# Masked graph attention followed by a hyperbolic mean aggregation over the adjacency

A Trainium2 kernel in raw Bass, and a series of changes to it. Each change is traced through the code, then its result is given.

The inputs have N = 4096 points and D = 256 features, so T = 32, HT = 16 and NG = 8. A value read from `fast` selects one of two branches for the attention layer, in which tensor forms the products, scalar the exponentials with their partial sums, and vector the maxima and the totals; the result `x1` is stored to `x1_scratch`. The second layer multiplies transposed adjacency chunks, split into high and low parts, with scaled points. Vector and scalar then compute a scale per point in `FINISH_PARTS`, handing steps to each other through `s_f` and `s_fa`, for the first 24 tiles inside the last chunks and for the rest afterwards. The sync queue reads `x1` back into `x1_all`, counted on `s_x1_all`; gpsimd adds it to the first 24 tiles of `res`, vector to the last eight, and sync stores each group of four tiles.

## The inputs

The reference program's inputs, by name, type and shape:

~~~text
x: float32 [4096, 256]
adj: float32 [4096, 4096]
L0_gnn_ptr: int32 [33]
L0_gnn_Wq: float32 [256, 256]
L0_gnn_bq: float32 [256]
L0_gnn_Wk: float32 [256, 256]
L0_gnn_bk: float32 [256]
L0_gnn_Wv: float32 [256, 256]
L0_gnn_bv: float32 [256]
L1_gnn_W: float32 [256, 256]
~~~

## The kernel

This version passes the check below. Parts that the changes do not touch are left out, as marked.

~~~python
import math
import concourse.bass as bass
from concourse import mybir
from contextlib import ExitStack
from dataclasses import dataclass
F32 = mybir.dt.float32
BF16 = mybir.dt.bfloat16
F32R = mybir.dt.float32r
I32 = mybir.dt.int32
ALU = mybir.AluOpType
ACT = mybir.ActivationFunctionType
AX = mybir.AxisListType
P = 128
LN_EPS = 1e-5
FAR = -1.0e6
EPS = 1e-10
CLIP = 1.0 - 1e-7
FURTHEST = math.atanh(1.0 - 2.0 ** -23)
TINY_ARG = 0.25
PUSHED_OUT = 1.0e30
UPPER_BANK = (5, 0)
POINT_FUNCTIONS = [(ACT.Sqrt, "squares", "roots"), (ACT.Ln, 5, 5), (ACT.Tanh, 3, 3)]
FINISH_FUNCTIONS = [(ACT.Sqrt, "squares", "roots"), (ACT.Ln, 5, 5), (ACT.Tanh, 1, 3)]
FINISH_CHUNKS = (1, 2, 4)
FIRST_BATCH = 24
@dataclass
class Step:
    n: object
    m: object
    par: int
    mp: int
    def plus(self, d):
        over = (self.par + d) // 2
        return Step(self.n + d, self.m + over, (self.par + d) % 2, (self.mp + over) % 2)
    def tile(self, half):
        return self.m + half * self.par
def step_at(n):
    return Step(n, n // 2, n % 2, (n // 2) % 2)
def graph_layers_kernel(nc, x, adj, ptr, Wq, bq, Wk, bk, Wv, bv, W, out):
    N, D = x.shape
    T = N // P
    HT = T // 2
    KD = D // P
    CH = 512
    BPC = CH // P
    NG = N // CH
    HALF = N // 2
    HC = HALF // CH
    NPTR = ptr.shape[0]
    QD = 4
    RB = P // QD
    QC = N // QD
    NQ = 4
    CC = QC // NQ
    KB = CC // RB
    PAIRS = HT // 2
    EARLY = PAIRS - 2
    XW = D + 2
    HALFWAY = HT // 2
    FIRST_CHUNKS = [(t, q) for q in range(NQ) for t in range(2)]
    HALF_SCALE = 0.5 / float(D) ** 0.5
    x_g = x.rearrange("(g j p) d -> g p j d", p=P, j=BPC)
    x_halves = x.rearrange("(h s p) d -> s p h d", p=P, h=2)
    adj_t = adj.rearrange("(t p) n -> t p n", p=P)
    adj_q = adj.rearrange("(t s r) (a f) -> t s a r f", s=QD, r=RB, a=QD)
    out_g = out.rearrange("(g j p) d -> g p j d", p=P, j=BPC)
    ctx = ExitStack()
    with ctx:
        def sb(name, shape, dt=F32):
            return ctx.enter_context(nc.sbuf_tensor(name, shape, dt))
        def sem(name):
            return ctx.enter_context(nc.semaphore(name))
        x1_dram = nc.dram_tensor("x1_scratch", [N, XW], F32, kind="Internal").ap()
        x1_pairs = x1_dram.rearrange("(i j p) d -> i p j d", j=2, p=P)[:, :, :, 0:D]
        x1_halves = x1_dram.rearrange("(h s p) d -> s p h d", p=P, h=2)
        x1_norms = x1_dram.rearrange("(a m u c) d -> a m c u d", a=QD, m=PAIRS, u=QD)
        w1 = sb("w1", [P, KD, D])
        bqk = sb("bqk", [P, 2, KD])
        junk = sb("junk", [P, 4, D], BF16)
        ident = sb("ident", [P, P])
        ident_b = sb("ident_b", [P, P], BF16)
        ones_b = sb("ones_b", [P, P], BF16)
        graph_col = sb("graph_col", [P, T])
        row_no = sb("row_no", [P, T])
        row_no_i = sb("row_no_i", [P, T], I32)
        ptr_i = sb("ptr_i", [P, NPTR], I32)
        ptr_f = sb("ptr_f", [P, NPTR])
        in_upper = sb("in_upper", [P, NPTR])
        below_end = sb("below_end", [P, NPTR])
# ... lines 90 to 107 left out
        mean_sq = sb("mean_sq", [P, 3, T])
        roots = sb("roots", [P, 3, T])
        alpha = sb("alpha", [P, T])
        v = [sb(f"v{i}", [P, T]) for i in range(9)]
        rec = sb("rec", [P, T])
# ... lines 113 to 122 left out
        def place(name, shape, where, offset=0, dt=F32):
            return nc.alloc_sbuf_tensor_at(name, shape, dt, offset=region[where] + offset)
# ... lines 125 to 132 left out
        def place_small(name, shape, dt=F32):
            words = 1
            for n in shape[1:]:
                words *= n
            first = next(small)
            for _ in range(-(-words // P) - 1):
                next(small)
            return place(name, shape, "small", first, dt)
# ... lines 141 to 165 left out
        wT_lo = place("wT_lo", [P, 3, KD, D], "small", 0, F32R)
        adjL = place("adjL", [P, 2, N], "adjL")
        adjU = place("adjU", [P, N], "adjU")
        scores = place("scores", [P, 2, HALF], "scores")
        mask_c = place("mask_c", [P, CH], "scores")
        factor_c = place("factor_c", [P, CH], "scores", CH * 4)
        near_c = place("near_c", [P, CH], "scores", 2 * CH * 4)
        X_hi = place("X_hi", [P, T, XW], "keys", 0, F32R)
        X_lo = place("X_lo", [P, T, XW], "keys", T * XW * 4, F32R)
        adjT_hi = [place(f"adjT_hi{i}", [P, KB, P], "scores", i * KB * P * 4, F32R) for i in range(4)]
        adjT_lo = [place(f"adjT_lo{i}", [P, KB, P], "keys", 2 * T * XW * 4 + i * KB * P * 4, F32R) for i in range(3)]
        adjT_lo.append(place("adjT_lo3", [P, KB, P], "graph", 0, F32R))
        res = place("res", [P, T, XW], "adjU")
        turned_2 = place("turned_2", [P, KB * P], "small", 47 * P * 4)
        x1_all = place("x1_all", [P, T, D], "qx")
        x1_all_2 = x1_all[:, :, :].rearrange("p (i j) d -> p i j d", j=2)
        qx_v = qx[:, :, :].rearrange("p (g j) c -> p g j c", j=BPC)
        quarters = lambda a: a.rearrange("p (u m) -> p u m", u=QD)
        EARLY_COLS = (slice(None), slice(None), slice(0, EARLY))
        LAST_COLS = (slice(None), slice(None), slice(EARLY, PAIRS))
        msq_slots = quarters(point_sq[:, 2])
        qx_slots = qx[:, :, :].rearrange("p (u m) c -> p u m c", u=QD)
        norms_slots = norms_in[:, :, :].rearrange("p (u m) w -> p u m w", u=QD)
        val_v = values[:, :, :].rearrange("p (g j) d -> p g j d", j=BPC)
        keysL_t = keysL[:, :, :].rearrange("p k (t c) -> p k t c", c=P)
        graph_t = graph_row[:, :].rearrange("p (t c) -> p t c", c=P)
        adjL_t = adjL[:, :, :].rearrange("p a (t c) -> p a t c", c=P)
        adjL_q = adjL[:, :, :].rearrange("p a (s f) -> p a s f", s=QD)
        def psum(name, banks):
            return ctx.enter_context(nc.psum_tensor(name, [P, banks * CH], F32))
        bank0, bank12, bank34, bank5, bank67 = (
# ... lines 197 to 260 left out
        g_mask = sem("general_exp_masked")
        s_f = sem("factor_step")
        s_fa = sem("factor_function")
        s_msq = sem("squares_of_pair_kept")
# ... lines 265 to 276 left out
        d_scaled = sem("mean_scaled")
        s_x1_all = sem("x1_back")
        s_out_first = sem("first_out_groups_ready")
        s_out = sem("last_out_groups_ready")
        s_stored = sem("out_stored")
        def wait(eng, s, value):
            if not isinstance(value, int) or value > 0:
                eng.wait_ge(s, value)
        def always(eng):
            eng.wait_ge(s_ident, 3)
        def steps(eng, step):
            for n in range(4):
                step(step_at(n))
            with eng.Fori(1, HT // 4 - 1) as i:
                for j in range(4):
                    step(Step(4 * i + j, 2 * i + j // 2, j % 2, j // 2))
            for n in range(HT - 4, HT):
                step(step_at(n))
        def mean_tiles(eng, step):
            with eng.Fori(1, T // 2 - 2) as i:
                for par in range(2):
                    step(2 * i + par, par)
            for t in range(T - 4, T):
                step(t, t % 2)
        def is_step(s, value):
            n = s.n if isinstance(s, Step) else s
            return isinstance(n, int) and n == value
        def after(s, value):
            n = s.n if isinstance(s, Step) else s
            return not isinstance(n, int) or n > value
        def place_of(t, q):
            return FIRST_CHUNKS.index((t, q)) if isinstance(t, int) and t < 2 else NQ * t + q
        def n_slot(n, q):
            return n % 4 if isinstance(n, int) else q
        def turns(s):
            return 16 * (s.n // 2 + 1) if isinstance(s.n, int) else s.n * 8 - 8 * s.par + 16
        block = ctx.enter_context(nc.Block())
        @block.sync
        def _(sp):
# ... lines 316 to 326 left out
            def x_group(g, par):
                sp.wait_ge(s_hT_ps, g - 1)
                sp.dma_start(xin[:, par], x_g[g]).then_inc(s_xin[par], 16)
# ... lines 330 to 332 left out
            def x_pair(s):
                wait(sp, s_x1, 2 * s.n - 2)
                sp.dma_start(xt[:, s.par], x_halves[s.tile(HALFWAY)]).then_inc(s_xt[s.par], 16)
            def x1_store(s):
                sp.wait_ge(s_csq, s.n + 1)
                sp.dma_start(x1_halves[s.tile(HALFWAY)], x1[:, :, :]).then_inc(s_x1_out, 16)
            def norms_back(m, stored):
                sp.wait_ge(s_x1_out, 16 * stored)
                back = s_norms if not isinstance(m, int) or m < EARLY else s_norms_last
                with nc.allow_non_contiguous_dma(reason="two words of each point"):
                    for a in range(QD):
                        sp.dma_start(norms_slots[a * RB:(a + 1) * RB, :, m, :], x1_norms[a, m, :, :, D:D + 2])\
                          .then_inc(back, 16)
            def mean_adj(t, par):
                for i in range(QD):
                    sp.dma_start(adjL_q[:, par, i], adj_q[t, i]).then_inc(d_adj[par], 16)
            sp.wait_ge(s_fast, 1)
            flag = sp.value_load(fast[0:1, 0:1], min_val=0, max_val=1)
            with sp.If(flag > 0):
# ... lines 352 to 355 left out
                def step(s):
                    nxt = s.plus(1)
                    if not is_step(s, HT - 1):
                        sp.wait_ge(s_qk_used, (HC + 1) * s.n + HC)
                        sp.dma_start(adjU[:, HALF:N], adj_t[nxt.tile(HALFWAY) + HT][:, HALF:N]).then_inc(s_window, 16)
                        wait(sp, s_expL, s.n)
                        sp.dma_start(adjL[:, nxt.par], adj_t[nxt.tile(HALFWAY)]).then_inc(s_adjL[nxt.par], 16)
# ... lines 363 to 365 left out
                    if not is_step(s, HT - 1):
                        sp.wait_ge(s_expB, s.n + 1)
                        sp.sem_inc(s_sync_seen, 1)
                        sp.dma_start(adjU[:, 0:HALF], adj_t[nxt.tile(HALFWAY) + HT][:, 0:HALF]).then_inc(s_beside, 16)
# ... lines 370 to 380 left out
            with sp.Else():
                sp.wait_ge(s_v_ps, 2 * NG)
                def pair(s):
                    x_pair(s)
                    for slot in range(2):
                        wait(sp, s_pT_ps, (2 * s.n + slot) * NG)
                        sp.dma_start(adjL[:, 0], adj_t[s.tile(HALFWAY) + HT * slot]).then_inc(g_adj, 16)
                    x1_store(s)
                steps(sp, pair)
                for m in range(PAIRS):
                    norms_back(m, HT)
                sp.wait_ge(s_mx, HT)
                mean_adj(0, 0)
                mean_adj(1, 1)
            def mean_adj_next(t, par):
                sp.wait_ge(d_turned, place_of(t, NQ - 1) + 1)
                mean_adj(t + 2, par)
            sp.wait_ge(s_x1_out, 16 * HT)
            sp.wait_ge(s_lo, T)
            def x1_back(i):
                sp.dma_start(x1_all_2[:, i], x1_pairs[i]).then_inc(s_x1_all, 16)
            for t in range(2):
                mean_adj_next(t, t)
                x1_back(t)
            with sp.Fori(1, HT - 1) as i:
                for par in range(2):
                    mean_adj_next(2 * i + par, par)
                x1_back(i + 1)
            for g in range(NG):
                if g * BPC < FIRST_BATCH:
                    sp.wait_ge(s_out_first, g + 1)
                else:
                    sp.wait_ge(s_out, g + 1 - FIRST_BATCH // BPC)
                sp.dma_start(out_g[g], res[:, g * BPC:(g + 1) * BPC, 0:D]).then_inc(s_stored, 16)
            sp.wait_ge(s_stored, 16 * NG)
        @block.gpsimd
        def _(pool):
            pool.iota(row_no_i[:, :], pattern=[[P, T]], base=0, channel_multiplier=1).then_inc(s_rows, 1)
            pool.memset(ident[:, :], 0.0).then_inc(s_ident, 1)
            pool.memset(ones_b[:, :], 1.0).then_inc(s_ident, 1)
            pool.wait_ge(s_ident, 2)
            pool.affine_select(out=ident[:, :], in_=ident[:, :], compare_op=ALU.not_equal, fill=1.0, base=0,
                               pattern=[[-1, P]], channel_multiplier=1).then_inc(s_ident, 1)
            pool.wait_ge(s_kq, 2 * KD * NG // 2 + KD)
            pool.wait_ge(s_fast, 1)
            flag = pool.value_load(fast[0:1, 0:1], min_val=0, max_val=1)
            def stage(t):
                always(pool)
                pool.tensor_copy(q_hi[:, :, :].rearrange("p k c -> p (k c)"), qx[:, t, 0:D])
                pool.drain()
                pool.tensor_tensor(q_lo[:, :, :].rearrange("p k c -> p (k c)"), qx[:, t, 0:D],
                                   q_hi[:, :, :].rearrange("p k c -> p (k c)").bitcast(F32), ALU.subtract)\
                    .then_inc(s_q, 1)
            def stage_low(t):
                always(pool)
                pool.tensor_copy(q_low[:, :, :].rearrange("p k c -> p (k c)"), qx[:, t, 0:D]).then_inc(s_q, 1)
            with pool.If(flag > 0):
                def stage_pair(s):
                    wait(pool, s_qk, (HC + 1) * s.n)
                    stage(s.tile(HALFWAY) + HT)
                    stage_low(s.tile(HALFWAY))
                def step(s):
                    if not is_step(s, HT - 1):
                        stage_pair(s.plus(1))
                    pool.wait_ge(s_own, s.n + 1)
                    always(pool)
                    pool.tensor_tensor(own[:, s.par, :], own[:, s.par, :], same[:, s.par, :], ALU.mult)\
                        .then_inc(s_own_m, 1)
                stage_pair(step_at(0))
                pool.wait_ge(s_kq, 2 * KD * NG)
                steps(pool, step)
            with pool.Else():
                def pair(s):
                    for slot in range(2):
                        wait(pool, g_qk, NG * (2 * s.n + slot))
                        stage(s.tile(HALFWAY) + HT * slot)
                        stage_low(s.tile(HALFWAY) + HT * slot)
                steps(pool, pair)
            pool.wait_ge(s_x1_all, 16 * HT)
            for t in range(FIRST_BATCH):
                pool.wait_ge(d_scaled, t + 1)
                last = pool.tensor_tensor(res[:, t, 0:D], res[:, t, 0:D], x1_all[:, t, :], ALU.add)
                if t % BPC == BPC - 1:
                    last.then_inc(s_out_first, 1)
        @block.tensor
        def _(pe):
            pe.wait_ge(s_ident, 3)
            pe.wait_ge(s_w, 16 * 3)
            for n in range(3):
                for h in range(KD):
                    for k in range(KD):
                        last = pe.transpose(bank[2 + n][:, k * D + h * P:k * D + (h + 1) * P],
                                            w_raw[:, n, h, k * P:(k + 1) * P], ident[:, :])
                last.then_inc(s_wt_ps, 1)
            def graph_numbers(g):
                pe.wait_ge(s_diag, g + 1)
                pe.wait_ge(s_kq, 4 * g + 1)
                pe.matmul(bank[2][:, :], ones_b[:, :], diag[:, g % 2, :], start=True, stop=True)\
                  .then_inc(s_grow_ps, 1)
# ... lines 480 to 487 left out
            def three(dst, a, b, a_cols, b_cols, k_first=True, k_last=True):
                for n, (i, j) in enumerate(((0, 0), (0, 1), (1, 0))):
                    last = pe.matmul(dst, a[i][a_cols], b[j][b_cols], start=(k_first and n == 0),
                                     stop=(k_last and n == 2))
                return last
            hT_parts, wT_parts = (hT_hi, hT_lo), (wT_hi, wT_lo)
            every = slice(None)
            def project(g, par):
                pe.wait_ge(s_hT, KD * (g + 1))
# ... lines 497 to 551 left out
            with pe.If(flag > 0):
                def scores_of(s):
                    pe.wait_ge(s_q, 2 * s.n + 2)
                    for c in range(HC + 1):
                        b = 1 + (s.par * (HC + 1) + c) % 2
                        wait(pe, s_qk_used, (HC + 1) * s.n + c - 1)
                        for k in range(KD):
# ... lines 559 to 561 left out
                            else:
                                last = pe.matmul(bank[b][:, 0:P], q_low[:, k, :], keysL_t[:, k, s.tile(HALFWAY), :],
# ... lines 564 to 579 left out
                def weigh(s, c):
# ... lines 581 to 589 left out
                    else:
                        wait(pe, s_x1, 2 * s.n)
                        last = pe.matmul(bank[6][:, 0:D], probT[:, b, 0, :], values[:, s.tile(HALFWAY), :], start=True,
# ... lines 593 to 673 left out
            def mean_tile(t, par):
                for q in range(NQ):
                    mean_chunk(t, par, q, NQ * t + q)
            mean_tiles(pe, mean_tile)
        @block.scalar
        def _(act):
            def deviation(g):
                act.wait_ge(s_var, g + 1)
                act.activation(rstd[:, :], mv[:, :, 1], ACT.Sqrt, bias=ln_eps[:, 0:1]).then_inc(s_std, 1)
            def relu_h(g, par):
                act.wait_ge(s_hT_ps, g + 1)
                wait(act, s_v_ps, 2 * g - 2)
                for k in range(KD):
                    act.activation(hT_hi[:, par, k, :], bank[k][:, :], ACT.Relu).then_inc(s_hT_hi, 1)
# ... lines 688 to 721 left out
            def cent_copy(s):
                act.wait_ge(s_cT_ps, s.n + 1)
                act.copy(centT[:, s.mp].rearrange("p k u (h a) c -> p h a (k u) c", a=2)[:, :, s.par],
                         bank[7][:, :].rearrange("p (h n c) -> p h n c", h=2, c=RB)).then_inc(s_cT, 1)
            def cent_squares(s):
                act.wait_ge(s_cent, 2 * s.n + 2)
                always(act)
                for slot in range(2):
                    last = act.activation(junk[:, slot], cent[:, slot], ACT.Square,
                                          accum_out=x1[:, slot, D + 1:D + 2])
                last.then_inc(s_csq, 1)
# ... lines 733 to 744 left out
            def asked():
                done[0] += 1
                act.wait_ge(s_f, done[0])
            def point_function(n, cols):
                asked()
                fn, src, dst = POINT_FUNCTIONS[n]
                if src == "squares":
                    for a in range(3):
                        last = act.activation(quarters(roots[:, a])[cols], quarters(point_sq[:, a])[cols], fn)
                    last.then_inc(s_fa, 1)
                else:
                    act.activation(quarters(v[dst][:, :])[cols], quarters(v[src][:, :])[cols], fn).then_inc(s_fa, 1)
            def points_high(m):
                for u in range(QD):
                    t = u * PAIRS + m
                    act.activation(X_hi[:, t, 0:D], qx[:, t, 0:D], ACT.Copy, scale=v[8][:, t:t + 1]).then_inc(s_hi, 1)
            def adj_high(n, q=0):
                act.wait_ge(d_turned, n + 1)
                wait(act, d_mm, n - 3)
                act.copy(adjT_hi[n_slot(n, q)][:, :, :].rearrange("p k c -> p (k c)"), turned[n_slot(n, q)])\
                   .then_inc(d_hi, 1)
# ... lines 766 to 768 left out
                def exp_upper_rest(s):
                    act.wait_ge(s_maxU, s.n + 1)
                    act.activation(adjU[:, 0:HALF], adjU[:, 0:HALF], ACT.Exp, scale=2.0 * FAR,
                                   bias=neg_top[:, s.par, 1:2], accum_out=esum[:, s.par, 1, 0:1]).then_inc(s_expB, 1)
                def exp_upper(s):
                    act.activation(scores[:, s.par, :], scores[:, s.par, :], ACT.Exp, scale=2.0,
                                   bias=neg_top[:, s.par, 1:2], accum_out=esum[:, s.par, 1, 1:2]).then_inc(s_expU, 1)
                def exp_own(s):
                    act.wait_ge(s_maxL, s.n + 1)
                    act.activation(own[:, s.par, :], own[:, s.par, :], ACT.Exp, scale=2.0,
                                   bias=neg_top[:, s.par, 0:1], accum_out=esum[:, s.par, 0, 1:2]).then_inc(s_own, 1)
                def exp_lower(s):
                    act.activation(adjL[:, s.par], adjL[:, s.par], ACT.Exp, scale=2.0 * FAR,
                                   bias=neg_top[:, s.par, 0:1], accum_out=esum[:, s.par, 0, 0:1]).then_inc(s_expL, 1)
# ... lines 783 to 826 left out
            with act.Else():
# ... lines 828 to 853 left out
                points_high(3)
            def function(fn, src, dst, squares, cols):
                asked()
                if src == "squares":
                    act.activation(roots[:, :, cols], squares[:, :, cols], fn).then_inc(s_fa, 1)
                else:
                    act.activation(v[dst][:, cols], v[src][:, cols], fn).then_inc(s_fa, 1)
            def mean_out(t, par):
                act.wait_ge(d_mm, place_of(t, NQ - 1) + 1)
                act.copy(res[:, t, :], mean_bank[par][:, 0:XW]).then_inc(d_nom, 1)
# ... lines 864 to 873 left out
            def mean_scaled(t):
                act.activation(res[:, t, 0:D], res[:, t, 0:D], ACT.Copy, scale=v[0][:, t:t + 1]).then_inc(d_scaled, 1)
# ... lines 876 to 915 left out
        def _(dve):
# ... lines 917 to 932 left out
            def low_h(g, par):
                for k in range(KD):
                    dve.wait_ge(s_hT_hi, KD * g + k + 1)
                    dve.scalar_tensor_tensor(out=hT_lo[:, par, k, :], in0=bank[k][:, :], scalar=0.0,
                                             in1=hT_hi[:, par, k, :].bitcast(F32), op0=ALU.max,
                                             op1=ALU.subtract).then_inc(s_hT, 1)
# ... lines 939 to 955 left out
            dve.wait_ge(s_small, 16 * 5)
            dve.tensor_scalar(bqk[:, 0], bqk[:, 0], HALF_SCALE, None, ALU.mult).then_inc(s_const, 1)
            statistics(1, 1)
            normalise(1, 1)
# ... lines 960 to 970 left out
            dve.drain()
            dve.tensor_reduce(border_hit[:, :], border_eq[:, :, :], AX.X, ALU.max)
            dve.tensor_tensor(in_upper[:, :], in_upper[:, :], below_end[:, :], ALU.mult)
            dve.drain()
# ... lines 975 to 978 left out
            dve.drain()
            dve.tensor_scalar(fast[:, :], checks[:, 2:3], float(HT), None, ALU.is_ge).then_inc(s_fast, 1)
            def diagonal(g):
                wait(dve, s_grow_ps, g - 1)
                for j in range(BPC):
                    t = g * BPC + j
                    last = dve.tensor_scalar(diag[:, g % 2, j * P:(j + 1) * P], ident_b[:, :],
                                             graph_col[:, t:t + 1], None, ALU.mult)
                last.then_inc(s_diag, 1)
            def project(g, par):
# ... lines 989 to 1008 left out
            def attend(groups, s, slot, b):
                dve.wait_ge(s_pv, groups)
                dve.wait_ge(s_xt[s.par], turns(s))
                wait(dve, s_x1_out, 16 * s.n)
                dve.scalar_tensor_tensor(out=x1[:, slot, 0:D], in0=bank[b][:, 0:D], scalar=tot[:, slot:slot + 1],
                                         in1=xt[:, s.par, slot], op0=ALU.mult, op1=ALU.add).then_inc(s_x1, 1)
            def centre(s):
# ... lines 1016 to 1025 left out
                for slot in range(2):
                    dve.tensor_scalar(cent[:, slot], x1[:, slot, 0:D], mv1[:, slot, 0:1], 0.0, ALU.subtract, ALU.max)\
                       .then_inc(s_cent, 1)
            taken = [0]
            def function_done():
                taken[0] += 1
                dve.wait_ge(s_fa, taken[0])
            def ts(o, a, s1, s2, op0, op1=ALU.bypass):
                last = dve.tensor_scalar(o, a, s1, s2, op0, op1) if s2 is not None else dve.tensor_scalar(o, a, s1, None, op0)
                return last
            def tt(o, a, b, op):
                return dve.tensor_tensor(o, a, b, op)
            def artanh_start(a, t1, t2):
                ts(t1, a, -1.0, 1.0, ALU.mult, ALU.add)
                ts(t2, a, 1.0, None, ALU.add)
                dve.drain()
                dve.reciprocal(t1, t1)
                dve.drain()
                tt(t1, t1, t2, ALU.mult).then_inc(s_f, 1)
            def artanh_series(a, t2, t3):
                tt(t2, a, a, ALU.mult)
                dve.drain()
                ts(t3, t2, 1.0 / 13, None, ALU.mult)
                for c in (11, 9, 7, 5, 3):
                    dve.drain()
                    dve.scalar_tensor_tensor(out=t3, in0=t3, scalar=1.0 / c, in1=t2, op0=ALU.add, op1=ALU.mult)
                dve.drain()
                dve.scalar_tensor_tensor(out=t3, in0=t3, scalar=1.0, in1=a, op0=ALU.add, op1=ALU.mult)
                ts(t2, a, TINY_ARG, None, ALU.is_lt)
            def artanh_end(o, t1, t2, t3):
                function_done()
                dve.scalar_tensor_tensor(out=t3, in0=t1, scalar=-0.5, in1=t3, op0=ALU.mult, op1=ALU.add)
                dve.drain()
                tt(t3, t3, t2, ALU.mult)
                dve.drain()
                dve.scalar_tensor_tensor(out=o, in0=t1, scalar=0.5, in1=t3, op0=ALU.mult, op1=ALU.add)
                dve.drain()
            V = [a[:, :] for a in v]
            Vh = [quarters(a[:, :]) for a in v]
            def points_root(c, products, back, loads):
                dve.wait_ge(back, 16 * loads)
                dve.wait_ge(s_msq, products)
                dve.tensor_copy(quarters(point_sq[:, 1])[c], norms_slots[..., 1][c])
                ts(quarters(point_sq[:, 0])[c], norms_slots[..., 0][c], LN_EPS, None, ALU.add).then_inc(s_f, 1)
            def points_norms(c):
                v0, v1, v2, v3, v4, v5, v6 = (a[c] for a in Vh[0:7])
                function_done()
                dve.reciprocal(v0, quarters(roots[:, 0])[c])
                dve.drain()
                tt(v1, v0, quarters(roots[:, 1])[c], ALU.mult)
                tt(v4, v0, quarters(roots[:, 2])[c], ALU.mult)
                dve.drain()
                ts(v3, v1, EPS, CLIP, ALU.max, ALU.min)
                ts(v1, v1, EPS, None, ALU.max)
                ts(v2, v4, EPS, None, ALU.max)
                ts(v4, v4, EPS, None, ALU.is_gt)
                dve.drain()
                artanh_start(v3, v5, v6)
            def points_series(c):
                v0, v1, v2, v3, v4, v5, v6, v7 = (a[c] for a in Vh[0:8])
                dve.drain()
                artanh_series(v3, v6, v7)
                dve.reciprocal(v1, v1)
                tt(v4, v4, v0, ALU.mult)
                dve.drain()
                tt(v1, v1, v2, ALU.mult)
                dve.reciprocal(v0, v2)
                dve.drain()
                tt(v4, v4, v0, ALU.mult)
            def points_scaled(c):
                v1, v3, v5, v6, v7 = (Vh[i][c] for i in (1, 3, 5, 6, 7))
                artanh_end(v3, v5, v6, v7)
                tt(v3, v3, v1, ALU.mult).then_inc(s_f, 1)
            def points_factor(c):
                v3, v4, v8 = (Vh[i][c] for i in (3, 4, 8))
                dve.drain()
                function_done()
                tt(v3, v3, v4, ALU.mult)
                dve.drain()
                tt(v4, v3, v3, ALU.mult)
                dve.drain()
                tt(v4, v4, quarters(point_sq[:, 2])[c], ALU.mult)
                dve.drain()
                ts(v4, v4, -1.0, 1.0, ALU.mult, ALU.add)
                dve.drain()
                dve.reciprocal(v4, v4)
                dve.drain()
                ts(v4, v4, 2.0, 1e-15, ALU.mult, ALU.max)
                dve.drain()
                tt(v8, v3, v4, ALU.mult).then_inc(s_f, 1)
            def points_edge(c):
                v4, v5, v6, v7 = (Vh[i][c] for i in (4, 5, 6, 7))
                ts(v5, v4, -1.0, None, ALU.add)
                dve.memset(v6, 1.0)
                dve.memset(v7, 0.0)
# ... lines 1121 to 1124 left out
                dve.drain()
                tt(quarters(X_lo[:, :, D])[c], v5, quarters(X_hi[:, :, D])[c].bitcast(F32), ALU.subtract)\
                    .then_inc(s_edge, 1)
            POINT_PARTS = (points_norms, points_series, points_scaled, points_factor, points_edge)
            def points_low(m):
                for u in range(QD):
                    t = u * PAIRS + m
                    dve.wait_ge(s_hi, m * QD + u + 1)
                    dve.scalar_tensor_tensor(out=X_lo[:, t, 0:D], in0=qx[:, t, 0:D], scalar=v[8][:, t:t + 1],
                                             in1=X_hi[:, t, 0:D].bitcast(F32), op0=ALU.mult,
                                             op1=ALU.subtract).then_inc(s_lo, 1)
            def points_early():
                points_root(EARLY_COLS, 2 * EARLY, s_norms, QD * EARLY)
                for part in POINT_PARTS:
                    part(EARLY_COLS)
            def adj_turn(t, par, q, n):
                arrived = 16 * QD * (t // 2 + 1) if isinstance(t, int) else 8 * QD * t - 8 * QD * par + 16 * QD
                if q == 0:
                    dve.wait_ge(d_adj[par], arrived)
                dve.transpose(turned[n_slot(n, q)].rearrange("p (b s r) -> p s b r", s=QD, r=RB),
                              adjL_q[:, par, :, q * CC:(q + 1) * CC].rearrange("p s (b c) -> p s b c", c=RB))\
                   .then_inc(d_turned, 1)
            def adj_low(n, q=0):
                hi = adjT_hi[n_slot(n, q)][:, :, :].rearrange("p k c -> p (k c)").bitcast(F32)
                dve.wait_ge(d_hi, n + 1)
                dve.tensor_tensor(adjT_lo[n_slot(n, q)][:, :, :].rearrange("p k c -> p (k c)"), turned[n_slot(n, q)],
                                  hi, ALU.subtract).then_inc(d_lo, 1)
            def first_turn(n):
                t, q = FIRST_CHUNKS[n]
                adj_turn(t, t, q, n)
            dve.wait_ge(s_grow, NG)
            flag = dve.value_load(fast[0:1, 0:1], min_val=0, max_val=1)
            with dve.If(flag > 0):
                def scores_upper(s):
                    dve.wait_ge(s_window, 16 * s.n + 16)
                    wait(dve, s_pT_ps, (HC + 1) * (s.n - 2) + HC)
                    for c in range(HC):
                        dve.wait_ge(s_qk, (HC + 1) * s.n + c + 1)
                        dve.sem_inc(s_seen, 1)
                        dve.tensor_tensor_reduce(out=scores[:, s.par, c * CH:(c + 1) * CH],
                                                 in0=adjU[:, HALF + c * CH:HALF + (c + 1) * CH],
                                                 in1=bank[1 + (s.par * (HC + 1) + c) % 2][:, :], scale=1.0,
                                                 scalar=-3.0e38, op0=ALU.add, op1=ALU.max,
                                                 accum_out=mx[:, c:c + 1]).then_inc(s_qk_used, 1)
                def scores_lower(s):
                    low = s.tile(HALFWAY)
                    wait(dve, s_own_m, s.n - 1)
                    dve.tensor_scalar(same[:, s.par, :], graph_t[:, low, :], graph_col[:, bass.ds(low, 1)], None, ALU.is_equal)
                    dve.drain()
                    dve.tensor_scalar(factor[:, :], same[:, s.par, :], 1.0 - FAR, FAR, ALU.mult, ALU.add)
# ... lines 1175 to 1177 left out
                def maximum(par, slot, done):
                    dve.drain()
                    dve.scalar_tensor_tensor(out=top[:, :], in0=least[:, :], scalar=FAR, in1=top[:, :],
                                             op0=ALU.mult, op1=ALU.max)
                    dve.drain()
                    dve.tensor_scalar(neg_top[:, par, slot:slot + 1], top[:, :], -2.0, None, ALU.mult).then_inc(done, 1)
                def maximum_upper(s):
                    dve.wait_ge(s_beside, 16 * s.n + 16)
                    dve.tensor_reduce(least[:, :], adjU[:, 0:HALF], AX.X, ALU.min)
                    dve.tensor_reduce(top[:, :], mx[:, 0:HC], AX.X, ALU.max)
                    maximum(s.par, 1, s_maxU)
                def maximum_lower(s):
                    low = s.tile(HALFWAY)
# ... lines 1191 to 1197 left out
                    dve.tensor_tensor_reduce(out=own[:, s.par, :], in0=far_part[:, :], in1=near_part[:, :], scale=1.0,
                                             scalar=-3.0e38, op0=ALU.add, op1=ALU.max, accum_out=top[:, :])
                    dve.tensor_reduce(least[:, :], adjL[:, s.par], AX.X, ALU.min)
                    maximum(s.par, 0, s_maxL)
                def sums(s):
                    dve.wait_ge(s_expL, s.n + 1)
                    dve.tensor_tensor(tot[:, :], esum[:, s.par, :, 0], esum[:, s.par, :, 1], ALU.add)
                    dve.drain()
                    dve.reciprocal(tot[:, :], tot[:, :])
                    dve.drain()
                def tiles_out(s):
                    attend((HC + 1) * s.n + HC, s, 1, UPPER_BANK[s.par])
                    attend((HC + 1) * s.n + HC + 1, s, 0, 6)
                    centre(s)
# ... lines 1212 to 1232 left out
            with dve.Else():
                def pair(s):
                    for slot in range(2):
                        n = 2 * s.n + slot
                        dve.wait_ge(g_adj, 16 * n + 16)
                        for c in range(NG):
                            cols = slice(c * CH, (c + 1) * CH)
                            dve.tensor_scalar(mask_c[:, :], graph_row[:, cols],
                                              graph_col[:, bass.ds(s.tile(HALFWAY) + HT * slot, 1)], None, ALU.is_equal)
# ... lines 1242 to 1248 left out
                            dve.tensor_tensor_reduce(out=adjL[:, 0, cols], in0=adjL[:, 0, cols], in1=near_c[:, :], scale=1.0,
                                                     scalar=-3.0e38, op0=ALU.add, op1=ALU.max, accum_out=mx[:, c:c + 1])
                            dve.drain()
                        dve.tensor_reduce(top[:, :], mx[:, 0:NG], AX.X, ALU.max)
                        dve.drain()
                        dve.tensor_scalar(neg_top[:, s.par, slot:slot + 1], top[:, :], -2.0, None, ALU.mult).then_inc(g_max, 1)
                        dve.wait_ge(g_exp, n + 1)
                        for c in range(NG):
                            cols = slice(c * CH, (c + 1) * CH)
                            dve.tensor_scalar(mask_c[:, :], graph_row[:, cols],
                                              graph_col[:, bass.ds(s.tile(HALFWAY) + HT * slot, 1)], None, ALU.is_equal)
# ... lines 1260 to 1300 left out
            adj_low(7)
            def finish_root(c):
                ts(mean_sq[:, 0, c], mean_sq[:, 1, c], -1.0, 1.0, ALU.mult, ALU.add)
                dve.drain()
                ts(mean_sq[:, 0, c], mean_sq[:, 0, c], EPS, None, ALU.max).then_inc(s_f, 1)
            def finish_mean(c):
                function_done()
                ts(V[0][:, c], roots[:, 0, c], 1.0, None, ALU.add)
                dve.drain()
                dve.reciprocal(V[0][:, c], V[0][:, c])
                dve.drain()
                tt(V[1][:, c], V[0][:, c], roots[:, 1, c], ALU.mult)
                dve.drain()
                ts(V[2][:, c], V[1][:, c], EPS, CLIP, ALU.max, ALU.min)
                ts(V[1][:, c], V[1][:, c], EPS, None, ALU.max)
                dve.drain()
                artanh_start(V[2][:, c], V[5][:, c], V[6][:, c])
            def finish_series(c):
                dve.drain()
                artanh_series(V[2][:, c], V[6][:, c], V[7][:, c])
                dve.reciprocal(V[1][:, c], V[1][:, c])
                dve.drain()
                tt(V[0][:, c], V[0][:, c], V[1][:, c], ALU.mult)
            def finish_scaled(c):
                artanh_end(V[2][:, c], V[5][:, c], V[6][:, c], V[7][:, c])
                tt(V[2][:, c], V[2][:, c], alpha[:, c], ALU.mult)
                dve.drain()
                dve.scalar_tensor_tensor(out=V[0][:, c], in0=V[2][:, c], scalar=FURTHEST, in1=V[0][:, c], op0=ALU.min,
                                         op1=ALU.mult)
                dve.drain()
                tt(V[1][:, c], V[0][:, c], roots[:, 2, c], ALU.mult)
                dve.drain()
                ts(V[1][:, c], V[1][:, c], EPS, None, ALU.max).then_inc(s_f, 1)
            def finish_exp(c):
                dve.drain()
                dve.reciprocal(V[2][:, c], V[1][:, c])
                dve.drain()
                tt(V[0][:, c], V[0][:, c], V[2][:, c], ALU.mult)
                dve.drain()
                function_done()
                tt(V[0][:, c], V[0][:, c], V[3][:, c], ALU.mult)
            FINISH_PARTS = (finish_root, finish_mean, finish_series, finish_scaled, finish_exp)
            def add_layer(t):
                last = dve.scalar_tensor_tensor(out=res[:, t, 0:D], in0=res[:, t, 0:D], scalar=v[0][:, t:t + 1],
                                                in1=x1_all[:, t, :], op0=ALU.mult, op1=ALU.add)
                if t % BPC == BPC - 1:
                    last.then_inc(s_out, 1)
            def mean_scales(t, tiles, ready):
                cols = bass.ds(t, tiles)
                dve.wait_ge(d_nom, ready)
                ts(sgn[:, 0:tiles], res[:, cols, D:D + 2], 0.0, 2.0, ALU.is_ge, ALU.mult)
                dve.drain()
                ts(sgn[:, 0:tiles], sgn[:, 0:tiles], -1.0, None, ALU.add)
                dve.drain()
                tt(size[:, 0:tiles], res[:, cols, D:D + 2], sgn[:, 0:tiles], ALU.mult)
                dve.drain()
                ts(rec[:, cols], size[:, 0:tiles, 0], EPS, None, ALU.max)
                tt(turn[:, cols], sgn[:, 0:tiles, 0], sgn[:, 0:tiles, 1], ALU.mult)
                dve.tensor_copy(alpha[:, cols], size[:, 0:tiles, 1])
                dve.drain()
                dve.reciprocal(rec[:, cols], rec[:, cols])
                dve.drain()
                tt(turn[:, cols], turn[:, cols], rec[:, cols], ALU.mult).then_inc(d_r, tiles)
            def mean_tile(t, par):
                if is_step(t, T - 4):
                    dve.wait_ge(d_sq, 1)
                for q in range(NQ):
                    if q < NQ - 1:
                        adj_turn(t, par, q + 1, NQ * t + q + 1)
                    elif not is_step(t, T - 1):
                        adj_turn(t + 1, 1 - par, 0, NQ * t + NQ)
                    adj_low(NQ * t + q, q)
                    n = NQ * (t - T + 4) + q if after(t, T - 5) and isinstance(t, int) else -1
                    if 0 <= n < len(FINISH_PARTS):
                        FINISH_PARTS[n](slice(0, FIRST_BATCH))
                    if n == len(FINISH_PARTS) - 1:
                        dve.drain().then_inc(d_v0, 1)
                    if q == 0 and par == 1:
                        mean_scales(t - 3, 2, t - 1)
            mean_tiles(dve, mean_tile)
            mean_scales(T - 2, 1, T - 1)
            mean_scales(T - 1, 1, T)
            dve.wait_ge(s_x1_all, 16 * HT)
            dve.wait_ge(d_sq, 2)
            for part in FINISH_PARTS:
                part(slice(FIRST_BATCH, T))
            dve.drain()
            for t in range(FIRST_BATCH, T):
                add_layer(t)
_INS = ["x", "adj", "L0_gnn_ptr", "L0_gnn_Wq", "L0_gnn_bq", "L0_gnn_Wk", "L0_gnn_bk", "L0_gnn_Wv", "L0_gnn_bv",
        "L1_gnn_W"]
def kernel(**inputs):
    import numpy as _np
    import concourse.bacc as _bacc
    from concourse import mybir as _mybir
    from concourse.bass_utils import run_bass_kernel_spmd as _run
    nc = _bacc.Bacc("TRN2", target_bir_lowering=False, num_devices=1, dynamic_dma_scratch_size=1024)
    arrays, args = {}, []
    for name in _INS:
        a = _np.ascontiguousarray(inputs[name])
        arrays[f"in_{name}"] = a
        args.append(nc.dram_tensor(f"in_{name}", a.shape, _mybir.dt.from_np(a.dtype), kind="ExternalInput").ap())
    shape = inputs["x"].shape
    args.append(nc.dram_tensor("out_x", shape, _mybir.dt.float32, kind="ExternalOutput").ap())
# ... lines 1405 to 1408 left out
~~~

## The check

Each version is built for the chip and then run in the instruction-level simulator with its race detector on. The run must end, and the outputs must be finite and agree with the reference within bounds. A version can fail by a data race (a PSUM bank conflict among them), a semaphore race, a deadlock, NaN or inf, wrong values, a read of memory that it has not written, or a refusal by the build. The simulator fills memory that was never written with NaN and refuses most reads of bytes that still belong to an earlier tile.

## Change 1, to the kernel above

~~~diff
--- before.py
+++ after.py
@@ -397,15 +397,16 @@
                 mean_adj(t + 2, par)
             sp.wait_ge(s_x1_out, 16 * HT)
             sp.wait_ge(s_lo, T)
+            for t in range(2):
+                mean_adj_next(t, t)
             def x1_back(i):
                 sp.dma_start(x1_all_2[:, i], x1_pairs[i]).then_inc(s_x1_all, 16)
-            for t in range(2):
-                mean_adj_next(t, t)
-                x1_back(t)
             with sp.Fori(1, HT - 1) as i:
                 for par in range(2):
                     mean_adj_next(2 * i + par, par)
-                x1_back(i + 1)
+                x1_back(i - 1)
+            for i in range(HT - 2, HT):
+                x1_back(i)
             for g in range(NG):
                 if g * BPC < FIRST_BATCH:
                     sp.wait_ge(s_out_first, g + 1)
@@ -456,7 +457,7 @@
                         stage(s.tile(HALFWAY) + HT * slot)
                         stage_low(s.tile(HALFWAY) + HT * slot)
                 steps(pool, pair)
-            pool.wait_ge(s_x1_all, 16 * HT)
+            pool.wait_ge(s_x1_all, 16 * FIRST_BATCH // 2)
             for t in range(FIRST_BATCH):
                 pool.wait_ge(d_scaled, t + 1)
                 last = pool.tensor_tensor(res[:, t, 0:D], res[:, t, 0:D], x1_all[:, t, :], ALU.add)
~~~

The change issues each `x1_back` load later on the sync queue, ending with two after the loop, and has gpsimd wait for `16 * FIRST_BATCH // 2` on `s_x1_all` instead of `16 * HT`. Two things are to be checked: whether the `x1_back` calls together load every pair of `x1_all` exactly once, and whether that count on `s_x1_all` means the first `FIRST_BATCH` tiles of `x1_all` have landed.

`sp.Fori(1, HT - 1)` runs i = 1 to 14, so `x1_back(i - 1)` loads pairs 0 to 13, and `for i in range(HT - 2, HT):` adds 14 and 15. Pair i is tiles 2i and 2i + 1, so sixteen loads cover the 32 tiles once and add 256 in all. This place holds.

`16 * FIRST_BATCH // 2` is 192, the sum of twelve loads, meant to be pairs 0 to 11. All sixteen loads share `s_x1_all`. Between those in the loop `mean_adj_next` waits for `d_turned`, which vector raises; it waits neither for an earlier `x1_back` to land nor for gpsimd. The Trainium skill, page "DMA: Bandwidth & Descriptors", states that each engine of a transfer adds its own one, and that a later transfer in flight can fill an earlier one's count.

The thirteenth load, pair 12 at i = 13, can be in flight while gpsimd still waits. Its increments, nominally 192 to 208, may help to meet 192 while part of an earlier pair is missing. The count names no fixed set of loads, so gpsimd's wait is a semaphore race.

Verdict: it fails with a semaphore race.

Result: the version failed with a semaphore race.

~~~text
SemaphoreRace: SP (I-923) increments semaphore 180:x1_back from 192 to 208 and is not ordered after Pool (I-1459)'s wait for it >= 192, which can be met by SP (I-923) (incremented it to 16), SP (I-923) (incremented it to 32), SP (I-923) (incremented it to 48), SP (I-923) (incremented it to 64), SP (I-923) (incremented it to 80), SP (I-923) (incremented it to 96), SP (I-923) (incremented it to 112), SP (I-923) (incremented it to 128), SP (I-923) (incremented it to 144), SP (I-923) (incremented it to 160), SP (I-923) (incremented it to 176), SP (I-923) (incremented it to 192) and also by SP (I-923) (incremented it to 32), SP (I-923) (incremented it to 48), SP (I-923) (incremented it to 64), SP (I-923) (incremented it to 80), SP (I-923) (incremented it to 96), SP (I-923) (incremented it to 112), SP (I-923) (incremented it to 128), SP (I-923) (incremented it to 144), SP (I-923) (incremented it to 160), SP (I-923) (incremented it to 176), SP (I-923) (incremented it to 192) and this update: on hardware the wait may pass after either.
~~~

## Change 2, to the kernel above

~~~diff
--- before.py
+++ after.py
@@ -397,11 +397,10 @@
                 mean_adj(t + 2, par)
             sp.wait_ge(s_x1_out, 16 * HT)
             sp.wait_ge(s_lo, T)
+            for t in range(2):
+                mean_adj_next(t, t)
             def x1_back(i):
                 sp.dma_start(x1_all_2[:, i], x1_pairs[i]).then_inc(s_x1_all, 16)
-            for t in range(2):
-                mean_adj_next(t, t)
-                x1_back(t)
             with sp.Fori(1, HT - 1) as i:
                 for par in range(2):
                     mean_adj_next(2 * i + par, par)
~~~

The change drops the two `x1_back(t)` calls that stood before the sync queue's loop and moves the definition of `x1_back` below the `mean_adj_next` calls there. Two things are to be checked: whether `s_x1_all` reaches the `16 * HT` that gpsimd and vector wait for, and whether the remaining `x1_back(i + 1)` calls fill every pair of `x1_all` that the final additions read.

`sp.Fori(1, HT - 1)` makes 14 trips, i = 1 to 14, so `x1_back(i + 1)` issues pairs 2 to 15. Fourteen loads of 16 bring `s_x1_all` to 224. Both `pool.wait_ge(s_x1_all, 16 * HT)` and `dve.wait_ge(s_x1_all, 16 * HT)` ask for 256, which is 32 more.

After the loop sync reaches `sp.wait_ge(s_out_first, g + 1)` with g = 0 and needs 1. Gpsimd raises `s_out_first` on its addition for t = 3, which stands behind its wait for 256. Sync therefore waits for gpsimd, gpsimd waits for two loads that sync's program does not contain, and vector is held at its own wait before the second batch. Nothing can move: a deadlock.

The coverage is wrong too. Pairs 0 and 1 are tiles 0 to 3, and `x1_all` is placed over "qx", so these tiles would hold older bytes when gpsimd adds them for t = 0 to 3. Those reads come after the wait that is never met, so the deadlock is met first.

Verdict: it deadlocks.

Result: the version deadlocked.

~~~text
DeadlockException: Deadlock detected!
simulate(): machine quiescent with 10 timeline(s) still parked — deadlock:
  The program has branches, so an instruction said to be still to come may never run.
  Core 0: PL is stuck at I-1457 (EventSemaphore, just before kernel.py:461): x1_back (Sem180) is 224 and must be >= 256. Everything found on this core that adds to it has run; SP I-923 (DMACopy, kernel.py:403) is the last in program order.
  Core 0: DVE is stuck at I-14957 (EventSemaphore, just before kernel.py:1033): x1_back (Sem180) is 224 and must be >= 256. Everything found on this core that adds to it has run; SP I-923 (DMACopy, kernel.py:403) is the last in program order.
[cut]
~~~

## Change 3, to the kernel above

~~~diff
--- before.py
+++ after.py
@@ -1323,10 +1323,20 @@
                 tt(V[0][:, c], V[0][:, c], V[1][:, c], ALU.mult)
             def finish_scaled(c):
                 artanh_end(V[2][:, c], V[5][:, c], V[6][:, c], V[7][:, c])
-                tt(V[2][:, c], V[2][:, c], alpha[:, c], ALU.mult)
-                dve.drain()
-                dve.scalar_tensor_tensor(out=V[0][:, c], in0=V[2][:, c], scalar=FURTHEST, in1=V[0][:, c], op0=ALU.min,
-                                         op1=ALU.mult)
+                tt(V[2][:, c], V[2][:, c], alpha[:, c], ALU.mult).then_inc(s_f, 1)
+            def finish_product(c):
+                function_done()
+                tt(V[0][:, c], V[0][:, c], V[2][:, c], ALU.mult)
+                dve.drain()
+                tt(V[1][:, c], V[0][:, c], roots[:, 1, c], ALU.mult)
+                dve.drain()
+                ts(V[2][:, c], V[1][:, c], EPS, CLIP, ALU.max, ALU.min)
+                ts(V[1][:, c], V[1][:, c], EPS, None, ALU.max)
+                dve.drain()
+                artanh_start(V[2][:, c], V[5][:, c], V[6][:, c])
+            def finish_log(c):
+                artanh_end(V[2][:, c], V[5][:, c], V[6][:, c], V[7][:, c])
+                tt(V[0][:, c], V[0][:, c], V[2][:, c], ALU.mult)
                 dve.drain()
                 tt(V[1][:, c], V[0][:, c], roots[:, 2, c], ALU.mult)
                 dve.drain()
~~~

The change ends `finish_scaled` after the product with `alpha`, removes the `FURTHEST` minimum, and puts the following steps into two new functions, `finish_product` and `finish_log`. Two things are to be checked: whether `FINISH_PARTS` runs every step that the final scale in `V[0]` needs, and whether each entry of `FINISH_FUNCTIONS` reads and writes the columns of `v` that the vector steps around it prepare and use.

`FINISH_PARTS = (finish_root, finish_mean, finish_series, finish_scaled, finish_exp)` stands as it was, so `finish_product` and `finish_log` are never called. `alpha` now reaches only `V[2]`, and `dve.reciprocal(V[2][:, c], V[1][:, c])` in `finish_exp` overwrites that. The product with `roots[:, 2, c]` sits in the uncalled `finish_log`. Neither factor enters `V[0]`.

The counts still agree: `finish_root`, `artanh_start` and `finish_scaled` raise `s_f` three times, `FINISH_FUNCTIONS` has three entries, and `function_done` is called three times. Nothing hangs.

The third entry, `(ACT.Tanh, 1, 3)`, reads `v[1]`. With s the reciprocal of `roots[:, 0]` plus one, `finish_mean` leaves r = max(s * `roots[:, 1]`, EPS) there, and `finish_series` turns it into 1/r and `V[0]` into s/r. `finish_scaled` no longer rewrites either, so `V[3]` is tanh(1/r). `finish_exp` then makes `V[2]` = r, `V[0]` = s, and finally s * tanh(1/r). Every row of `res` in both batches is multiplied by a scale without the `alpha` step, so the output values are wrong.

Verdict: it gives wrong values.

Result: the version gave wrong values.

~~~text
output 0 (4096, 256): relative error 4.587e-02 (under 2e-2 is asked for); farthest at (3219, 72): 0.25570937991142273 for 0.5117305517196655
~~~

## Change 4, to the kernel above

~~~diff
--- before.py
+++ after.py
@@ -405,7 +405,6 @@
             with sp.Fori(1, HT - 1) as i:
                 for par in range(2):
                     mean_adj_next(2 * i + par, par)
-                x1_back(i + 1)
             for g in range(NG):
                 if g * BPC < FIRST_BATCH:
                     sp.wait_ge(s_out_first, g + 1)
~~~

The change removes the `x1_back(i + 1)` call from the sync queue's loop and leaves the two `x1_back(t)` calls before that loop. Two things are to be checked: whether every tile of `x1_all` that gpsimd and `add_layer` read has been loaded, and whether the increments of `s_x1_all` add up to the `16 * HT` that both engines wait for.

The calls that remain are `x1_back(0)` and `x1_back(1)`. `x1_all_2` splits the tiles with `j=2`, so they load tiles 0 to 3. Gpsimd reads `x1_all[:, t, :]` for t = 0 to 23 and `add_layer` reads t = 24 to 31, so 28 of the 32 tiles are never loaded. Those reads would find whatever the "qx" region held before, but both readers stand behind a wait on `s_x1_all`, which they reach first.

Each load adds 16, so `s_x1_all` ends at 32. `pool.wait_ge(s_x1_all, 16 * HT)` and `dve.wait_ge(s_x1_all, 16 * HT)` ask for 256, which is 224 more than will ever come.

Sync leaves its loop and stops at `sp.wait_ge(s_out_first, g + 1)` for g = 0. That semaphore is raised by gpsimd's addition for t = 3, behind gpsimd's wait. Gpsimd needs loads from sync, sync has none left and needs gpsimd's first group, and vector cannot begin its second batch. The three engines stay parked: a deadlock.

Verdict: it deadlocks.

Result: the version deadlocked.

~~~text
DeadlockException: Deadlock detected!
simulate(): machine quiescent with 10 timeline(s) still parked — deadlock:
  The program has branches, so an instruction said to be still to come may never run.
  Core 0: PL is stuck at I-1446 (EventSemaphore, just before kernel.py:461): x1_back (Sem180) is 32 and must be >= 256. Everything found on this core that adds to it has run; SP I-849 (DMACopy, kernel.py:401) is the last in program order.
  Core 0: DVE is stuck at I-14946 (EventSemaphore, just before kernel.py:1033): x1_back (Sem180) is 32 and must be >= 256. Everything found on this core that adds to it has run; SP I-849 (DMACopy, kernel.py:401) is the last in program order.
[cut]
~~~

## Change 5, to the kernel above

~~~diff
--- before.py
+++ after.py
@@ -456,7 +456,7 @@
                         stage(s.tile(HALFWAY) + HT * slot)
                         stage_low(s.tile(HALFWAY) + HT * slot)
                 steps(pool, pair)
-            pool.wait_ge(s_x1_all, 16 * HT)
+            pool.wait_ge(s_x1_all, 16 * 4)
             for t in range(FIRST_BATCH):
                 pool.wait_ge(d_scaled, t + 1)
                 last = pool.tensor_tensor(res[:, t, 0:D], res[:, t, 0:D], x1_all[:, t, :], ALU.add)
~~~

The change lowers the gpsimd wait on `s_x1_all` from `16 * HT` to `16 * 4` and leaves the `x1_back` loads as they are. Two things are to be checked: whether `16 * 4` on `s_x1_all` means all `FIRST_BATCH` tiles of `x1_all` that gpsimd adds have landed, and whether the `d_scaled` waits order each addition after the load of its tile.

Sixteen loads raise `s_x1_all` by 16 each: `x1_back(0)` and `x1_back(1)` before the loop, then `x1_back(i + 1)` for i = 1 to 14. A load moves two tiles, so `16 * 4` is the sum of four loads, at best tiles 0 to 7, while gpsimd adds tiles 0 to 23. Even those eight are not assured. The fifth load, nominally 64 to 80, is issued in trip i = 3; between the fourth load and it sync waits on `d_turned` only, so it can be in flight during gpsimd's wait. The Trainium skill's page "DMA: Bandwidth & Descriptors" states that a later transfer's early engine completions can fill an earlier one's count. The wait for 64 can thus be met by different sets of loads.

`d_scaled` is raised by `mean_scaled` on scalar, which reads `res` and `v[0]`. The first batch's `v[0]` is finished inside `mean_tiles(dve, mean_tile)`, before vector's own `dve.wait_ge(s_x1_all, 16 * HT)`. So `d_scaled` carries no arrival of `x1_all`. The additions are unordered against their loads, and the wait is a semaphore race.

Verdict: it fails with a semaphore race.

Result: the version failed with a semaphore race.

~~~text
SemaphoreRace: SP (I-925) increments semaphore 180:x1_back from 64 to 80 and is not ordered after Pool (I-1459)'s wait for it >= 64, which can be met by SP (I-843) (incremented it to 16), SP (I-849) (incremented it to 32), SP (I-925) (incremented it to 48), SP (I-925) (incremented it to 64) and also by SP (I-849) (incremented it to 32), SP (I-925) (incremented it to 48), SP (I-925) (incremented it to 64) and this update: on hardware the wait may pass after either.
~~~
